# Software-pipelining of the attention phase: schedule of the q/k transposes, double-buffered product copies, and the VectorE product task split in two

A Trainium2 kernel in raw Bass, reviewed for correctness before it was run.

## The reference

~~~python
import numpy as np
import jax
import jax.numpy as jnp
def _softmax(x, axis=-1):
    return jax.nn.softmax(x, axis=axis)
def _gelu(x):
    return jax.nn.gelu(x, approximate=True)
def _silu(x):
    return jax.nn.silu(x)
def _sigmoid(x):
    return jax.nn.sigmoid(x)
def _layernorm(x, axis=-1, eps=1e-05):
    m = jnp.mean(x, axis=axis, keepdims=True)
    v = jnp.var(x, axis=axis, keepdims=True)
    return (x - m) / jnp.sqrt(v + eps)
def _scatter_add(tgt, idx, src, axis=0):
    return tgt.at[idx].add(src)
def _segment_sum(src, seg, n):
    return jax.ops.segment_sum(src, seg, n)
kernel_name = 'mk_adaln_ffn_d1_seqx_r4_beae27'
def setup_inputs(seed: int=0):
    np.random.seed(seed)
    _w = jnp.asarray
    def _rec_inputs():
        import jax
        import jax.numpy as jnp
        _rk = jax.random.key(seed)
        x = -0.0003929 + 0.9999 * jax.random.normal(jax.random.fold_in(_rk, 1), (8, 256, 512), jnp.float32)
        _lenS = 256 - jax.random.randint(jax.random.fold_in(_rk, 7), (8,), 0, max(1, 256 // 4) + 1, jnp.int32)
        _lenS2 = 256 - jax.random.randint(jax.random.fold_in(_rk, 8), (8,), 0, max(1, 256 // 4) + 1, jnp.int32)
        cond_2048 = 0.00782532 + 1.00527 * jax.random.normal(jax.random.fold_in(_rk, 11), (8, 512), jnp.float32)
        return (x, cond_2048)
    x, cond_2048 = _rec_inputs()
    def _L0_cond_setup():
        import jax, jax.numpy as jnp
        import numpy as np
        HEADS = 16
        EPS = 1e-06
        def _rms_norm(x, g):
            xf = x.astype(jnp.float32)
            y = xf * jax.lax.rsqrt(jnp.mean(xf * xf, axis=-1, keepdims=True) + EPS)
            return y.astype(x.dtype) * g
        key = jax.random.key(seed)
        ks = jax.random.split(key, 6)
        b, n, dim, emb_dim = (4, 512, 512, 512)
        d_head = dim // HEADS
        return {'x': jax.random.normal(ks[0], (b, n, dim), jnp.float32), 'emb': jax.random.normal(ks[1], (b, 1, emb_dim), jnp.float32), 'W_emb': jax.random.normal(ks[2], (emb_dim, 2 * dim), jnp.float32) * emb_dim ** (-0.5), 'b_emb': jnp.zeros((2 * dim,), jnp.float32), 'g_norm': jnp.ones((dim,), jnp.float32), 'W_qkv': jax.random.normal(ks[3], (dim, 3 * dim), jnp.float32) * dim ** (-0.5), 'g_q': jnp.ones((d_head,), jnp.float32), 'g_k': jnp.ones((d_head,), jnp.float32), 'W_out': jax.random.normal(ks[4], (dim, dim), jnp.float32) * dim ** (-0.5)}
    _L0_cond_all = _L0_cond_setup()
    _L0_cond_in = {k: v for k, v in _L0_cond_all.items() if k in ('W_emb', 'b_emb', 'g_norm', 'W_qkv', 'g_q', 'g_k', 'W_out')}
    del _L0_cond_all
    def _L0_ffn_setup():
        import jax, jax.numpy as jnp
        import numpy as np
        H = 512
        I = 256
        E = 32
        K = 4
        N_SHARED = 1
        EPS = 1e-06
        def _rmsnorm(x, w, eps=EPS):
            var = jnp.mean(jnp.square(x), axis=-1, keepdims=True)
            return x * jax.lax.rsqrt(var + eps) * w
        def _moe_core(x, gate_w, w13, w2):
            T = x.shape[0]
            N = T * K
            C = 2 * N // E
            logits = jnp.einsum('th,eh->te', x.astype(jnp.float32), gate_w.astype(jnp.float32))
            scores = jax.nn.softmax(logits, axis=-1)
            topk_w, topk_ids = jax.lax.top_k(scores, K)
            topk_w = topk_w / jnp.sum(topk_w, axis=-1, keepdims=True)
            flat_ids = topk_ids.reshape(-1)
            flat_w = topk_w.reshape(-1)
            order = jnp.argsort(flat_ids)
            sorted_eid = flat_ids[order]
            tok = order // K
            counts = jnp.zeros((E,), jnp.int32).at[flat_ids].add(1)
            starts = jnp.cumsum(counts) - counts
            pos = jnp.arange(N) - starts[sorted_eid]
            buf = jnp.zeros((E, C, x.shape[1]), x.dtype).at[sorted_eid, pos].set(x[tok], mode='drop')
            gu = jnp.einsum('ech,ehf->ecf', buf, w13)
            g, u = jnp.split(gu, 2, axis=-1)
            act = jax.nn.silu(g) * u
            eo = jnp.einsum('eci,eih->ech', act, w2)
            out_slots = eo[sorted_eid, pos]
            routed = jnp.zeros_like(x).at[tok].add(out_slots * flat_w[order][:, None])
            return routed
        key = jax.random.key(seed)
        ks = jax.random.split(key, 8)
        s = 1.0 / np.sqrt(H)
        si = 1.0 / np.sqrt(I)
        return {'hidden_states': jax.random.normal(ks[0], (1, 1024, H), jnp.float32), 'norm_w': jnp.ones((H,), jnp.float32), 'gate_w': jax.random.normal(ks[1], (E, H), jnp.float32) * s, 'w13': jax.random.normal(ks[2], (E, H, 2 * I), jnp.float32) * s, 'w2': jax.random.normal(ks[3], (E, I, H), jnp.float32) * si, 'shared_gate_w': jax.random.normal(ks[4], (H, I * N_SHARED), jnp.float32) * s, 'shared_up_w': jax.random.normal(ks[5], (H, I * N_SHARED), jnp.float32) * s, 'shared_down_w': jax.random.normal(ks[6], (I * N_SHARED, H), jnp.float32) * si}
    _L0_ffn_all = _L0_ffn_setup()
    _L0_ffn_in = {k: v for k, v in _L0_ffn_all.items() if k in ('norm_w', 'gate_w', 'w13', 'w2', 'shared_gate_w', 'shared_up_w', 'shared_down_w')}
    del _L0_ffn_all
    return {'x': x, 'cond_2048': cond_2048, 'L0_cond_W_emb': _L0_cond_in['W_emb'], 'L0_cond_b_emb': _L0_cond_in['b_emb'], 'L0_cond_g_norm': _L0_cond_in['g_norm'], 'L0_cond_W_qkv': _L0_cond_in['W_qkv'], 'L0_cond_g_q': _L0_cond_in['g_q'], 'L0_cond_g_k': _L0_cond_in['g_k'], 'L0_cond_W_out': _L0_cond_in['W_out'], 'L0_ffn_norm_w': _L0_ffn_in['norm_w'], 'L0_ffn_gate_w': _L0_ffn_in['gate_w'], 'L0_ffn_w13': _L0_ffn_in['w13'], 'L0_ffn_w2': _L0_ffn_in['w2'], 'L0_ffn_shared_gate_w': _L0_ffn_in['shared_gate_w'], 'L0_ffn_shared_up_w': _L0_ffn_in['shared_up_w'], 'L0_ffn_shared_down_w': _L0_ffn_in['shared_down_w']}
def reference(x, cond_2048, L0_cond_W_emb, L0_cond_b_emb, L0_cond_g_norm, L0_cond_W_qkv, L0_cond_g_q, L0_cond_g_k, L0_cond_W_out, L0_ffn_norm_w, L0_ffn_gate_w, L0_ffn_w13, L0_ffn_w2, L0_ffn_shared_gate_w, L0_ffn_shared_up_w, L0_ffn_shared_down_w):
    import jax
    import jax.numpy as jnp
    def _L0_cond_ref(x, emb, W_emb, b_emb, g_norm, W_qkv, g_q, g_k, W_out):
        import jax, jax.numpy as jnp
        import numpy as np
        HEADS = 16
        EPS = 1e-06
        def _rms_norm(x, g):
            xf = x.astype(jnp.float32)
            y = xf * jax.lax.rsqrt(jnp.mean(xf * xf, axis=-1, keepdims=True) + EPS)
            return y.astype(x.dtype) * g
        b, n, dim = x.shape
        h = HEADS
        d = dim // h
        scale_shift = emb @ W_emb + b_emb
        scale, shift = jnp.split(scale_shift, 2, axis=-1)
        xn = _rms_norm(x, g_norm) * (1.0 + scale) + shift
        qkv = xn @ W_qkv
        qkv = qkv.reshape(b, n, 3, h, d)
        q, k, v = jnp.moveaxis(qkv, 2, 0)
        q = jnp.swapaxes(q, 1, 2)
        k = jnp.swapaxes(k, 1, 2)
        v = jnp.swapaxes(v, 1, 2)
        q = _rms_norm(q, g_q)
        k = _rms_norm(k, g_k)
        logits = jnp.einsum('bhqd,bhkd->bhqk', q, k) * d ** (-0.5)
        attn = jax.nn.softmax(logits, axis=-1)
        o = jnp.einsum('bhqk,bhkd->bhqd', attn, v)
        o = jnp.swapaxes(o, 1, 2).reshape(b, n, dim)
        return o + o @ W_out
    def _L0_ffn_ref(hidden_states, norm_w, gate_w, w13, w2, shared_gate_w, shared_up_w, shared_down_w):
        import jax, jax.numpy as jnp
        import numpy as np
        H = 512
        I = 256
        E = 32
        K = 4
        N_SHARED = 1
        EPS = 1e-06
        def _rmsnorm(x, w, eps=EPS):
            var = jnp.mean(jnp.square(x), axis=-1, keepdims=True)
            return x * jax.lax.rsqrt(var + eps) * w
        def _moe_core(x, gate_w, w13, w2):
            T = x.shape[0]
            N = T * K
            C = 2 * N // E
            logits = jnp.einsum('th,eh->te', x.astype(jnp.float32), gate_w.astype(jnp.float32))
            scores = jax.nn.softmax(logits, axis=-1)
            topk_w, topk_ids = jax.lax.top_k(scores, K)
            topk_w = topk_w / jnp.sum(topk_w, axis=-1, keepdims=True)
            flat_ids = topk_ids.reshape(-1)
            flat_w = topk_w.reshape(-1)
            order = jnp.argsort(flat_ids)
            sorted_eid = flat_ids[order]
            tok = order // K
            counts = jnp.zeros((E,), jnp.int32).at[flat_ids].add(1)
            starts = jnp.cumsum(counts) - counts
            pos = jnp.arange(N) - starts[sorted_eid]
            buf = jnp.zeros((E, C, x.shape[1]), x.dtype).at[sorted_eid, pos].set(x[tok], mode='drop')
            gu = jnp.einsum('ech,ehf->ecf', buf, w13)
            g, u = jnp.split(gu, 2, axis=-1)
            act = jax.nn.silu(g) * u
            eo = jnp.einsum('eci,eih->ech', act, w2)
            out_slots = eo[sorted_eid, pos]
            routed = jnp.zeros_like(x).at[tok].add(out_slots * flat_w[order][:, None])
            return routed
        B, S, Hd = hidden_states.shape
        residual = hidden_states
        h = _rmsnorm(hidden_states, norm_w)
        x = h.reshape(-1, Hd)
        routed = _moe_core(x, gate_w, w13, w2)
        shared = jax.nn.silu(x @ shared_gate_w) * (x @ shared_up_w) @ shared_down_w
        out = residual + (routed + shared).reshape(B, S, Hd)
        return out
    x = x + _L0_ffn_ref(_L0_cond_ref(x, cond_2048[:, None, :], L0_cond_W_emb, L0_cond_b_emb, L0_cond_g_norm, L0_cond_W_qkv, L0_cond_g_q, L0_cond_g_k, L0_cond_W_out), L0_ffn_norm_w, L0_ffn_gate_w, L0_ffn_w13, L0_ffn_w2, L0_ffn_shared_gate_w, L0_ffn_shared_up_w, L0_ffn_shared_down_w)
    return x
_drawn_inputs = setup_inputs
def setup_inputs(seed=0):
    import zlib
    import numpy as np
    out = dict(_drawn_inputs(seed))
    spreads = {'L0_cond_b_emb': (0.0, 0.1),
     'L0_cond_g_norm': (1.0, 0.2),
     'L0_cond_g_q': (1.0, 0.2),
     'L0_cond_g_k': (1.0, 0.2),
     'L0_ffn_norm_w': (1.0, 0.2)}
    factors = {}
    for name, (base, spread) in spreads.items():
        noise = np.random.default_rng([zlib.crc32(name.encode()), seed]).standard_normal(out[name].shape)
        drawn = base * np.exp(spread * noise) if base else spread * noise
        out[name] = jnp.asarray(drawn.astype(out[name].dtype))
    for name, factor in factors.items():
        out[name] = (out[name] * factor).astype(out[name].dtype)
    return out
~~~

## The kernel before

This version passed the check below.

Parts that the change does not touch are left out, as marked.

~~~python
from contextlib import ExitStack
import concourse.bass as bass
from concourse import mybir
F32 = mybir.dt.float32
F32R = mybir.dt.float32r
I32 = mybir.dt.int32
U32 = mybir.dt.uint32
ALU = mybir.AluOpType
ACT = mybir.ActivationFunctionType
AX_X = mybir.AxisListType.X
P = 128
NB, SEQ, D = 8, 256, 512
KC = D // P
HEADS, DH = 16, 32
TPB = SEQ // P
NT = NB * TPB
NTOK = NB * SEQ
HPC = P // DH
HPU = 2
UNITS = HEADS // HPU
BLK = HPU * TPB
E, I, TOPK = 32, 256, 4
IC = I // P
CAP = 2 * NTOK * TOPK // E
CH = CAP // P
SH = NTOK // CAP
W1N, W2N = KC * 2 * I, IC * D
WN = W1N + W2N
WBUF = 3
OBUF = 4
FIRST, LAST, MID1, MID2 = range(OBUF)
PIECE = D
PIECES = WN // PIECE
PIECES1 = W1N // PIECE
EPS = 1e-6
SKIP = 1 << 20
BIG = [("op", -1, 0), ("op", -1, 1), ("k", 1, 0), ("q", 1, 0), ("k", 1, 1), ("q", 1, 1), ("v", 1, 0), ("v", 1, 1)]
SMALL = [
    [("qk", 0, 2, 0)],
    [("xT", 1, 1, 1)],
    [("qk", 0, 3, 0), ("nT", -1, 0, 1)],
    [("rt", -1, 0, 0), ("nT", -1, 1, 1)],
    [("rt", -1, 1, 0)],
    [],
    [("qk", 1, 0, 0)],
    [("qk", 1, 1, 0), ("xT", 2, 0, 1)],
]
XS = {0: (1, 1), 6: (2, 0)}
KQ_ORDER = {("k", 0): 0, ("q", 0): 1, ("k", 1): 2, ("q", 1): 3}
def exists(b, off, first, last, before_last):
    if off == -1:
        return not first
    if off == 1:
        return not last
    if off == 2:
        return not (last or before_last)
    return True
def two_before(tile, t):
    return tile if t == 0 else tile - 1
def head_of(u, a):
# ... lines 61 to 65 left out
def adaln_moe_kernel(nc, x, cond, W_emb, b_emb, g_norm, W_qkv, g_q, g_k, W_out, norm_w, gate_w, w13, w2,
                     w_gate, w_up, w_down, out):
    xn_d = nc.dram_tensor("xn_scratch", [NTOK, D], F32).ap()
    tab_d = nc.dram_tensor("slot_table", [E * CAP, 1], I32).ap()
    eo_d = nc.dram_tensor("expert_rows", [NTOK + E * CAP, D], F32).ap()
# ... lines 71 to 74 left out
    with ExitStack() as ctx:
        def sb(name, shape, dt=F32):
            return ctx.enter_context(nc.sbuf_tensor(name, shape, dt))
        def pb(name, shape):
            return ctx.enter_context(nc.psum_tensor(name, shape, F32))
        def sem(name):
            return ctx.enter_context(nc.semaphore(name))
# ... lines 82 to 95 left out
        ident = sb("ident", [P, P])
        tri = sb("tri", [P, P])
        ones = sb("ones", [P, P])
        iota_e = sb("iota_e", [P, E])
        tok_id = sb("tok_id", [P, NT], I32)
        zeros_f = sb("zeros_f", [P, 2, D])
        zeros_i = sb("zeros_i", [P, P], I32)
        xsq = sb("xsq", [P, D])
        ssx = sb("ssx", [P, 2])
        rsx = sb("rsx", [P, 2])
        sq = sb("sq", [P, D])
        ss = sb("ss", [P, HEADS])
        rs = sb("rs", [P, HEADS])
        eps_x, eps_h, eps_kq = sb("eps_x", [P, 1]), sb("eps_h", [P, 1]), sb("eps_kq", [P, HEADS])
        minus_half = sb("minus_half", [P, HEADS])
        kq_sb = sb("kq_sb", [P, D])
        nmax = sb("nmax", [P, 2, BLK])
        sums = sb("sums", [P, 2, BLK])
        rsums = sb("rsums", [P, 2, BLK])
        probs = sb("probs", [P, 2, BLK, SEQ])
        probsT = sb("probsT", [P, HPU, TPB, SEQ])
        oT = sb("oT", [P, TPB, KC, P])
        h_sb = sb("h_sb", [P, D])
        hsq = sb("hsq", [P, D])
        ssh = sb("ssh", [P, 2])
        rsh = sb("rsh", [P, 2])
        xn = sb("xn", [P, 2, D])
        xnT = sb("xnT", [P, KC, P])
        lg = sb("lg", [P, NT, E])
        top8 = sb("top8", [P, NT, 8])
        idx8 = sb("idx8", [P, NT, 8], U32)
        idxf = sb("idxf", [P, NT, TOPK])
        wexp = sb("wexp", [P, NT, TOPK])
        wsum = sb("wsum", [P, NT])
        wrec = sb("wrec", [P, NT])
# ... lines 131 to 159 left out
        def early(name, shape, dt=F32):
            return first_use.enter_context(nc.sbuf_tensor(name, shape, dt))
# ... lines 162 to 228 left out
        HI_PIECES = (range(0, 3), range(3, 4), range(4, PIECES))
        LO_PIECES = (range(0, 2), range(2, 4), range(4, PIECES))
        NO_PIECES = ((), (), ())
# ... lines 232 to 234 left out
        def _(sp):
# ... lines 236 to 314 left out
            def finish(i, more):
                for a in range(2):
                    sp.wait_ge(acc_done, 2 * i + a + 1)
                    sp.dma_start(out_t[2 * i + a], x_all[:, 2 * i + a, :]).then_inc(out_stored, 16)
                    if more:
                        load_shared(2 * i + 2 + a, a)
# ... lines 321 to 325 left out
        def _(pool):
            def pool_wait(sem, value):
                wait(pool, sem, value)
                if not isinstance(value, int):
# ... lines 330 to 337 left out
            pool.memset(minus_half[:, :], -0.5).then_inc(ident_raw, 1)
            pool_wait(ident_raw, 5)
            pool.affine_select(out=ident[:, :], in_=ident[:, :], compare_op=ALU.not_equal, fill=1.0, base=0,
                               pattern=[[-1, P]], channel_multiplier=1).then_inc(consts_ready, 1)
# ... lines 342 to 347 left out
            for i in range(HPC):
                pool.dma_start(gqk[i * DH:(i + 1) * DH, 0:1], g_q.rearrange("(p a) -> p a", a=1)).then_inc(small_loaded, 16)
                pool.dma_start(gqk[i * DH:(i + 1) * DH, 1:2], g_k.rearrange("(p a) -> p a", a=1)).then_inc(small_loaded, 16)
            pool.dma_start(nw[:, :], norm_w.rearrange("(a d) -> a d", a=1).to_broadcast([P, D])).then_inc(small_loaded, 16)
            pool.dma_start(gate_rows[:, :], gate_w).then_inc(gate_loaded, 16)
            pool_wait(zeros_set, 2)
            pool.dma_start(tab_d.rearrange("(p n) a -> p (n a)", p=P), zeros_i[:, :]).then_inc(table_cleared, 16)
            def rsqrt(out, squares, width, plus_eps, eps_added, done, n):
                pool_wait(done, n)
                pool.tensor_scalar(plus_eps[:, :], squares, width * EPS, None, ALU.add).then_inc(eps_added, 1)
                pool_wait(eps_added, n + 1)
                pool.tensor_tensor(out, plus_eps[:, :], minus_half[:, 0:plus_eps.shape[1]], ALU.pow).then_inc(done, 1)
            def input_rs(b, t):
                tile = TPB * b + t
                pool_wait(xsq_done, tile + 1)
                pool_wait(xs_ready, tile - 1)
                rsqrt(rsx[:, t:t + 1], ssx[:, t:t + 1], D, eps_x, x_eps, rsx_done, tile)
            def product_rs(kind, b, t):
                tile = TPB * b + t
                if kind == "op":
                    pool_wait(hsq_done, tile + 1)
                    pool_wait(xn_ready, two_before(tile, t))
                    rsqrt(rsh[:, t:t + 1], ssh[:, t:t + 1], D, eps_h, h_eps, rsh_done, tile)
                elif kind != "v":
                    n = n_kq(b) + KQ_ORDER[kind, t]
                    pool_wait(kq_ss, n + 1)
                    pool_wait(kq_hat, n)
                    rsqrt(rs[:, :], ss[:, :], DH, eps_kq, kq_eps, kq_rs, n)
            input_rs(0, 0)
            input_rs(0, 1)
            input_rs(1, 0)
            for kind, _, t in BIG[2:]:
                product_rs(kind, 0, t)
            def body(b, first, last, before_last):
                pool_wait(v_ready, TPB * (b + 1))
                pool_wait(pv_done, UNITS * b)
                pool.tensor_copy(v_sb[:, :, :], v_next[:, :, :]).then_inc(v_moved, 1)
                for u in range(UNITS):
                    if u in XS and exists(b, XS[u][0], first, last, before_last):
                        input_rs(b + XS[u][0], XS[u][1])
# ... lines 388 to 393 left out
            def shared_rows(j):
                for c in range(CH):
                    if not (isinstance(j, int) and j == 0):
                        pool_wait(xt_done, (j - 1) * CH + c + 1)
                    pool.dma_start(xrows[:, c, :], xn_t[j * CH + c]).then_inc(rows_in[c], 16)
            pool_wait(xn_stored, 16 * NT)
            shared_rows(0)
            shared_rows(1)
            pool_wait(scat_ready, 1)
            pool_wait(table_cleared, 16)
            GROUP = 4
            with pool.Fori(0, NT // GROUP) as i:
                pool.tensor_copy(scat_cur[:, :, :], scat_i[:, bass.ds(i * GROUP, GROUP), :]).then_inc(scat_copied, 1)
                pool.tensor_copy(tok_cur[:, :], tok_id[:, bass.ds(i * GROUP, GROUP)]).then_inc(scat_copied, 1)
                pool_wait(scat_copied, 2 * i + 2)
                for g in range(GROUP):
                    for k in range(TOPK):
                        pool.indirect_dma_start(
                            out=tab_d, out_offset=bass.IndirectOffsetOnAxis(ap=scat_cur[:, g, k:k + 1], axis=0),
                            in_=tok_cur[:, g:g + 1], in_offset=None,
                            bounds_check=E * CAP - 1, oob_is_err=False).then_inc(scattered, 16)
                pool_wait(scattered, 16 * GROUP * TOPK * (i + 1))
            pool.dma_start(tab_i[:, :], tab_d.rearrange("(p n) a -> p (n a)", p=P)).then_inc(tab_loaded, 16)
            shared_rows(2)
            shared_rows(3)
            def gather(e):
                for c in range(CH):
                    loads = SH + e if c < 2 or isinstance(e, int) else loads_of(pool, e - 1, c) + 1
                    pool_wait(rows_in[c], 16 * loads)
                pool.tensor_copy(idx_cur[:, :], idx_all[:, bass.ds(e * CH, CH)]).then_inc(idx_copied, 1)
                pool_wait(idx_copied, e + 1)
                if isinstance(e, int) and e == 0:
                    prev = (SH - 1) * CH - 1
# ... lines 427 to 430 left out
                def rows(c):
                    pool_wait(xt_done, (prev + c + 2) if c < 2 else before + 1)
                    pool.indirect_dma_start(
                        out=xrows[:, c, :], out_offset=None, in_=xn_d,
# ... lines 435 to 443 left out
                with pool.Else():
                    pass
            pool_wait(idx_ready, 1)
            pool_wait(meta_ready, 1)
            gather(0)
            with pool.Fori(1, E) as e:
                gather(e)
            pool_wait(eo_complete, 2)
            def gather_slots(i, a, tile):
                if i is not None:
                    pool_wait(acc_done, 2 * i + a + 1)
                pool.tensor_copy(slot_cur[:, a, :], slot_i[:, tile, :]).then_inc(slot_copied, 1)
                pool_wait(slot_copied, tile + 1)
                for k in range(TOPK):
                    pool.indirect_dma_start(
# ... lines 459 to 466 left out
        def _(pe):
# ... lines 468 to 483 left out
            def scores(b, u):
                n = UNITS * b + u
                wait(pe, qk_ready, KC * b + u // 2 + 1)
                wait(pe, exp_done, n - 1)
                for a in range(HPU):
# ... lines 489 to 493 left out
                mm.then_inc(scores_ready, 1)
            def small(task, b, u, in_loop=True):
                kind, off, t, bank = task
                tile = TPB * (b + off) + t
                n = UNITS * b + u
                if in_loop:
                    wait(pe, pT_sb0 if bank == 0 else pT_sb1, n + 1)
                if kind == "xT":
                    wait(pe, xs_ready, tile + 1)
                    transposes(psP[:, bank, :, :], xs[:, t, :]).then_inc(xT_ps, 1)
                if kind == "nT":
                    wait(pe, xn_ready, tile + 1)
                    transposes(psP[:, bank, :, :], xn[:, t, :]).then_inc(nT_ps, 1)
                if kind == "qk":
                    wait(pe, kq_hat, n_kq(b + off) + 4)
                    for i, m in enumerate((KQ_ORDER["q", 0], KQ_ORDER["q", 1], KQ_ORDER["k", 0], KQ_ORDER["k", 1])):
                        tr = pe.transpose(psP[:, bank, i, :], qk_hat[:, m, t * P:(t + 1) * P], ident[:, :])
# ... lines 511 to 521 left out
            def big(task, b, psF_free):
# ... lines 523 to 526 left out
                if kind == "op":
                    wait(pe, oT_ready, KC * (b + off + 1))
                    product(oT[:, t, :, :], wout).then_inc(h_ps, 1)
                else:
                    wait(pe, xT_sb, tile + 1)
                    j = "qkv".index(kind)
                    product(xmT[:, t, :, :], wqkv[:, :, j * D:(j + 1) * D]).then_inc(v_ps if kind == "v" else kq_ps, 1)
            def psF_copied(b, u, first, last):
                while True:
# ... lines 536 to 546 left out
                return kq_copied, n_kq(b) + KQ_ORDER[kind, t] + 1
            pe.wait_ge(ss_added, 1)
            pe.wait_ge(gateT_sb, 1)
            for t in range(TPB):
                small(("xT", 0, t, t), 0, 0, in_loop=False)
            pe.wait_ge(wqkv_loaded, 16)
            before = []
            for kind, _, t in BIG[2:]:
                big((kind, 0, t), 0, before)
                before = [copy_of(kind, 0, t)]
            small(("xT", 1, 0, 1), 0, 0, in_loop=False)
            small(("qk", 0, 0, 0), 0, 0, in_loop=False)
            pe.wait_ge(qk_ready, 1)
            small(("qk", 0, 1, 0), 0, 0, in_loop=False)
            pe.wait_ge(wout_ready, 1)
            def body(b, first, last, before_last):
                def transposed_probs(u):
                    n = UNITS * b + u
                    wait(pe, probs_ready, n + 1)
                    if u:
                        held = [(k, b + off, t) for k, off, t, _ in SMALL[u - 1] if exists(b, off, first, last, before_last)]
                    else:
                        held = [("qk", b, 1)] + ([] if last else [("xT", b + 1, 0)])
                    for kind, bb, t in held:
                        done = {"xT": xT_sb, "nT": nT_ready, "qk": qk_ready, "rt": lg_ready}[kind]
                        wait(pe, done, (KC if kind == "qk" else TPB) * bb + t + 1)
                    for a in range(HPU):
                        for t in range(TPB):
                            for c in range(TPB):
                                tr = pe.transpose(psP[:, a, c * TPB + t, :], probs[:, u % 2, a * TPB + t, c * P:(c + 1) * P], ident[:, :])
                    tr.then_inc(pT_ps, 1)
                def product_of(u):
                    if exists(b, BIG[u][1], first, last, before_last):
                        big(BIG[u], b, psF_copied(b, u, first, last))
                scores(b, 0)
# ... lines 582 to 698 left out
        def _(act):
            def input_square(b, t):
                tile = TPB * b + t
                wait(act, x_loaded, 16 * (b + 1))
                wait(act, rsx_done, tile - 1)
                wait(act, xsq_done, tile)
                act.activation(xsq[:, :], x_all[:, tile, :], ACT.Square, accum_out=ssx[:, t:t + 1]).then_inc(xsq_done, 1)
            def product_read(kind, b, t):
                tile = TPB * b + t
                if kind == "v":
                    wait(act, v_ps, tile + 1)
                    wait(act, v_moved, b)
                    act.activation(v_next[:, t, :], psF[:, :], ACT.Copy).then_inc(v_ready, 1)
                elif kind == "op":
                    wait(act, h_ps, tile + 1)
                    wait(act, xn_ready, tile)
                    act.activation(h_sb[:, :], psF[:, :], ACT.Copy).then_inc(h_copied, 1)
                    wait(act, h_copied, tile + 1)
                    wait(act, rsh_done, two_before(tile, t))
                    wait(act, hsq_done, tile)
                    act.activation(hsq[:, :], h_sb[:, :], ACT.Square, accum_out=ssh[:, t:t + 1]).then_inc(hsq_done, 1)
                else:
                    n = n_kq(b) + KQ_ORDER[kind, t]
                    wait(act, kq_ps, n + 1)
                    wait(act, kq_hat, n)
                    act.activation(kq_sb[:, :], psF[:, :], ACT.Copy).then_inc(kq_copied, 1)
                    wait(act, kq_copied, n + 1)
                    wait(act, kq_ss, n)
                    act.activation(sq[:, :], kq_sb[:, :], ACT.Square).then_inc(kq_sq, 1)
            def small_read(kind, b, t, bank):
                tile = TPB * b + t
                if kind == "nT":
                    wait(act, nT_ps, tile + 1)
                    act.activation(xnT[:, :, :], psP[:, bank, :, :], ACT.Copy).then_inc(nT_ready, 1)
                if kind == "qk":
                    wait(act, qk_ps, KC * b + t + 1)
                    act.activation(qT[:, :, t, :], psP[:, bank, 0:TPB, :], ACT.Copy, scale=gqk[:, 2:3])
                    act.activation(kT[:, t, :, :], psP[:, bank, TPB:2 * TPB, :], ACT.Copy).then_inc(qk_ready, 1)
            input_square(0, 0)
            input_square(0, 1)
            act.wait_ge(embT_ps, 1)
            act.activation(embT[:, :, :], psP[:, 0, :, 0:NB], ACT.Copy).then_inc(embT_sb, 1)
            act.wait_ge(gateT_ps, 1)
            act.activation(gateT[:, :, :], psP[:, 1, :, 0:E], ACT.Copy).then_inc(gateT_sb, 1)
            input_square(1, 0)
            act.wait_ge(gqk_ready, 1)
            for kind, _, t in BIG[2:]:
                product_read(kind, 0, t)
            small_read("qk", 0, 0, 0)
            small_read("qk", 0, 1, 0)
            def body(b, first, last, before_last):
                def exps(u):
                    n = UNITS * b + u
                    wait(act, max_ready, n + 1)
                    wait(act, pT_ps, n - 1)
                    wait(act, sums_read, n - 1)
                    for i in range(BLK):
                        ex = act.activation(probs[:, u % 2, i, :], psS[:, u % 2, i // TPB, i % TPB, :], ACT.Exp,
                                            bias=nmax[:, u % 2, i:i + 1], accum_out=sums[:, u % 2, i:i + 1])
                    ex.then_inc(exp_done, 1)
                def probs_read(u):
                    wait(act, pT_ps, UNITS * b + u + 1)
                    act.activation(probsT[:, 1, :, :].rearrange("p c n -> p (c n)"),
                                   psP[:, 1, :, :].rearrange("p c n -> p (c n)"), ACT.Copy).then_inc(pT_sb1, 1)
                def product_task(u):
                    kind, off, t = BIG[u]
                    if exists(b, off, first, last, before_last):
# ... lines 766 to 787 left out
            def weights_hi(f, i):
                raw, hi, _ = piece_of(f, i)
                act.activation(hi, raw, ACT.Copy).then_inc(w_hi, 1)
            batches(act, body)
            for t in range(TPB):
# ... lines 793 to 797 left out
            def rows_hi(k):
                act.wait_ge(xt_done, k + 1)
                act.activation(xT_hi[:, :, :], psXT, ACT.Copy).then_inc(xhi_done, 1)
            def out_rows(k, buf, stored):
                act.wait_ge(g2_done, k + 1)
                wait(act, orow_stored[buf], 16 * stored)
                act.activation(orow[:, buf, :], psG2, ACT.Copy).then_inc(orow_ready, 1)
            def front(k, more=True, split=None, pieces=()):
                act.wait_ge(g1_done, k + 1)
# ... lines 807 to 811 left out
            def back(k, k_before, buf, stored, split=None, pieces=()):
                if buf is not None:
                    out_rows(k_before, buf, stored)
                act.wait_ge(ht_done, k + 1)
                act.activation(hidT_hi[:, :, :], psHT, ACT.Copy).then_inc(hhi_done, 1)
                for i in pieces:
                    weights_hi(split, i)
# ... lines 819 to 861 left out
            act.wait_ge(meta_ready, 1)
            front(SH * CH)
            with act.Fori(0, E - 1) as e:
                expert(e, False)
            expert(E - 1, True)
        @block.vector
        def _(dve):
            def input_scale(b, t):
                tile = TPB * b + t
                wait(dve, rsx_done, tile + 1)
                wait(dve, xT_ps, tile - 1)
                dve.tensor_scalar(xs[:, t, :], x_all[:, tile, :], rsx[:, t:t + 1], None, ALU.mult).then_inc(xs_ready, 1)
            def product_read(kind, b, t):
                tile = TPB * b + t
                if kind == "op":
                    wait(dve, h_copied, tile + 1)
                    dve.tensor_tensor(x_all[:, tile, :], h_sb[:, :], x_all[:, tile, :], ALU.add).then_inc(h_added, 1)
                    wait(dve, rsh_done, tile + 1)
                    wait(dve, xn_free, two_before(tile, t))
                    wait(dve, nT_ps, two_before(tile, t))
                    dve.scalar_tensor_tensor(out=xn[:, t, :], in0=h_sb[:, :], scalar=rsh[:, t:t + 1], in1=nw[:, :],
                                             op0=ALU.mult, op1=ALU.mult).then_inc(xn_ready, 1)
                elif kind != "v":
                    m = KQ_ORDER[kind, t]
                    n = n_kq(b) + m
                    wait(dve, kq_sq, n + 1)
                    wait(dve, kq_rs, n)
                    dve.reduce_sum(ss[:, :], sq[:, :].rearrange("p (h d) -> p h d", d=DH), AX_X).then_inc(kq_ss, 1)
                    wait(dve, kq_rs, n + 1)
                    wait(dve, qk_ps, KC * b)
                    dve.tensor_tensor(qk_hat[:, m, :].rearrange("p (h d) -> p h d", d=DH),
                                      kq_sb[:, :].rearrange("p (h d) -> p h d", d=DH),
                                      rs[:, :].unsqueeze(2).to_broadcast([P, HEADS, DH]), ALU.mult).then_inc(kq_hat, 1)
            def small_read(kind, b, t, bank):
                tile = TPB * b + t
                if kind == "xT":
                    wait(dve, xT_ps, tile + 1)
                    for k in range(KC):
                        ts = dve.tensor_scalar(xmT[:, t, k, :], psP[:, bank, k, :], scale_m[:, b, k:k + 1],
                                               shift_m[:, b, k:k + 1], ALU.mult, ALU.add)
                    ts.then_inc(xT_sb, 1)
                if kind == "rt":
                    wait(dve, rt_ps, tile + 1)
                    dve.tensor_copy(lg[:, tile, :], psP[:, bank, 0, 0:E]).then_inc(lg_ready, 1)
            input_scale(0, 0)
# ... lines 907 to 909 left out
            dve.tensor_tensor(ss_emb[:, :, :], psF[:, 0:2 * KC * NB].rearrange("p (j b) -> p j b", b=NB),
                              bemb[:, :].unsqueeze(2).to_broadcast([P, 2 * KC, NB]), ALU.add).then_inc(ss_added, 1)
            dve.tensor_scalar(gnorm[:, :], gnorm[:, :], float(D) ** 0.5, None, ALU.mult).then_inc(mod_step, 1)
            dve.wait_ge(ss_added, 1)
            dve.wait_ge(mod_step, 1)
            dve.scalar_tensor_tensor(out=scale_m[:, :, :], in0=ss_emb[:, 0:KC, :].rearrange("p k b -> p b k"), scalar=1.0,
                                     in1=gnorm[:, :].unsqueeze(1).to_broadcast([P, NB, KC]),
                                     op0=ALU.add, op1=ALU.mult).then_inc(mod_ready, 1)
            dve.tensor_copy(shift_m[:, :, :], ss_emb[:, KC:2 * KC, :].rearrange("p k b -> p b k")).then_inc(mod_ready, 1)
            dve.tensor_scalar(nw[:, :], nw[:, :], float(D) ** 0.5, None, ALU.mult).then_inc(nw_ready, 1)
            dve.scalar_tensor_tensor(out=gqk[:, 2:3], in0=gqk[:, 0:1], scalar=float(DH) ** 0.5, in1=gqk[:, 1:2],
                                     op0=ALU.mult, op1=ALU.mult).then_inc(gqk_ready, 1)
            dve.wait_ge(mod_ready, 2)
            dve.wait_ge(nw_ready, 1)
            small_read("xT", 0, 0, 0)
            small_read("xT", 0, 1, 1)
            input_scale(1, 0)
            for kind, _, t in BIG[2:]:
                product_read(kind, 0, t)
            small_read("xT", 1, 0, 1)
            dve.wait_ge(wout_loaded, 16)
            dve.wait_ge(consts_ready, 2)
            for k in range(KC):
                tt = dve.tensor_tensor(wout[:, k, k * P:(k + 1) * P], wout[:, k, k * P:(k + 1) * P], ident[:, :], ALU.add)
            tt.then_inc(wout_ready, 1)
            def body(b, first, last, before_last):
                def row_max(u):
                    n = UNITS * b + u
                    wait(dve, scores_ready, n + 1)
                    wait(dve, exp_done, n - 1)
                    dve.tensor_reduce(nmax[:, u % 2, :].rearrange("p (a t) -> p a t", a=HPU), psS[:, u % 2, :, :, :],
                                      AX_X, ALU.max, negate=True).then_inc(max_ready, 1)
                def normalise(u):
                    n = UNITS * b + u
                    wait(dve, exp_done, n + 1)
                    wait(dve, probs_ready, n - 1)
                    dve.reciprocal(rsums[:, u % 2, :], sums[:, u % 2, :]).then_inc(sums_read, 1)
                    wait(dve, sums_read, n + 1)
                    for i in range(BLK):
                        ts = dve.tensor_scalar(probs[:, u % 2, i, :], probs[:, u % 2, i, :], rsums[:, u % 2, i:i + 1], None, ALU.mult)
                    ts.then_inc(probs_ready, 1)
                def probs_read(u):
                    wait(dve, pT_ps, UNITS * b + u + 1)
                    dve.tensor_copy(probsT[:, 0, :, :].rearrange("p c n -> p (c n)"),
                                    psP[:, 0, :, :].rearrange("p c n -> p (c n)")).then_inc(pT_sb0, 1)
                def product_task(u):
                    if u < 0:
                        return
                    kind, off, t = BIG[u]
                    if exists(b, off, first, last, before_last):
                        product_read(kind, b + off, t)
                row_max(0)
                normalise(0)
                for u in range(UNITS):
                    n = UNITS * b + u
                    if u:
                        probs_read(u)
                    if u + 1 < UNITS:
                        row_max(u + 1)
                    product_task(u - 1)
                    if u + 1 < UNITS:
                        normalise(u + 1)
                    if not u:
                        probs_read(u)
                    for kind, off, t, bank in SMALL[u]:
                        if exists(b, off, first, last, before_last):
                            small_read(kind, b + off, t, bank)
                    if u % 2:
                        wait(dve, pv_done, n + 1)
                        dve.tensor_copy(oT[:, :, u // 2, :], psO[:, 0:SEQ].rearrange("p (t n) -> p t n", n=P)).then_inc(oT_ready, 1)
                    if last and u < PIECES:
                        weights_lo(0, u)
                    if u in XS and exists(b, XS[u][0], first, last, before_last):
                        input_scale(b + XS[u][0], XS[u][1])
            def weights_lo(f, i):
                raw, hi, lo = piece_of(f, i)
                dve.wait_ge(w_hi, PIECES * f + i + 1)
                dve.tensor_tensor(lo, raw, hi, ALU.subtract).then_inc(w_split, 1)
            batches(dve, body)
            for t in range(TPB):
                product_read("op", NB - 1, t)
            for t in range(TPB):
                small_read("rt", NB - 1, t, 0)
            def hidden(k):
                wait(dve, sg_ready, k + 1)
                dve.tensor_tensor(hid[:, :], psG1[:, I:2 * I], sg[:, :], ALU.mult).then_inc(hid_ready, 1)
            def rows_lo(k):
                dve.wait_ge(xhi_done, k + 1)
                dve.tensor_tensor(xT_lo[:, :, :], psXT, xT_hi[:, :, :], ALU.subtract).then_inc(xTs_ready, 1)
            def front(k, more=True, split=None, pieces=()):
                hidden(k)
                if more:
                    rows_lo(k + 1)
# ... lines 1003 to 1026 left out
            dve.wait_ge(rt_step, 3)
            dve.reduce_sum(mask[:, :, :], onehot[:, :, :, :].rearrange("p t k e -> p t e k"), AX_X).then_inc(mask_ready, 1)
            dve.memset(carry[:, 0, :], 0.0).then_inc(rt_step, 1)
            rows_lo(0)
# ... lines 1031 to 1034 left out
            for t in range(NT):
                dve.wait_ge(rt_step, 4 + t)
                dve.tensor_tensor(carry[:, t + 1, :], carry[:, t, :], psO[:, t * E:(t + 1) * E], ALU.add).then_inc(rt_step, 1)
            done = 4 + NT
            dve.wait_ge(rt_step, done)
            dve.tensor_tensor(pos[:, :, :], psF[:, :].rearrange("p (t e) -> p t e", e=E), carry[:, 0:NT, :], ALU.add).then_inc(rt_step, 1)
            dve.wait_ge(rt_step, done + 1)
            dve.tensor_tensor(onehot[:, :, :, :], onehot[:, :, :, :], pos[:, :, :].unsqueeze(2).to_broadcast([P, NT, TOPK, E]),
                              ALU.mult).then_inc(rt_step, 1)
            dve.wait_ge(rt_step, done + 2)
            dve.reduce_sum(posk[:, :, :], onehot[:, :, :, :], AX_X).then_inc(rt_step, 1)
            dve.wait_ge(rt_step, done + 3)
            dve.tensor_scalar(over[:, :, :], posk[:, :, :], float(CAP), float(SKIP), ALU.is_ge, ALU.mult).then_inc(rt_step, 1)
            dve.tensor_scalar(posk[:, :, :], posk[:, :, :], float(CAP - 1), None, ALU.min).then_inc(rt_step, 1)
            dve.wait_ge(rt_step, done + 5)
            dve.scalar_tensor_tensor(out=slot[:, :, :], in0=idxf[:, :, :], scalar=float(CAP), in1=posk[:, :, :],
                                     op0=ALU.mult, op1=ALU.add).then_inc(rt_step, 1)
            dve.wait_ge(rt_step, done + 6)
            dve.tensor_tensor(scat_i[:, :, :], slot[:, :, :], over[:, :, :], ALU.add).then_inc(scat_ready, 1)
            dve.tensor_scalar(slot_i[:, :, :], slot[:, :, :], float(NTOK), None, ALU.add).then_inc(slots_ready, 1)
            total = carry[0:1, NT, :]
            dve.tensor_scalar(cnt[:, 0, 0, :], total, float(2 * P), None, ALU.is_gt).then_inc(cnt_step, 1)
            dve.tensor_scalar(cnt[:, 0, 1, :], total, float(3 * P), None, ALU.is_gt).then_inc(cnt_step, 1)
            dve.wait_ge(cnt_step, 2)
            dve.tensor_tensor(cnt_sum[:, 0, :], cnt[:, 0, 0, :], cnt[:, 0, 1, :], ALU.add).then_inc(cnt_step, 1)
            src, dst, spare, done = cnt[:, 0, :, :], cnt[:, 1, :, :], cnt[:, 2, :, :], 3
            sh = 1
            while sh < E:
                dve.wait_ge(cnt_step, done)
                dve.tensor_copy(dst[:, :, 0:sh], src[:, :, 0:sh]).then_inc(cnt_step, 1)
                dve.tensor_tensor(dst[:, :, sh:E], src[:, :, sh:E], src[:, :, 0:E - sh], ALU.add).then_inc(cnt_step, 1)
                done += 2
                src, dst, spare = dst, spare, src
                sh *= 2
            dve.wait_ge(cnt_step, done)
            dve.tensor_scalar(meta_f[:, :, 1], cnt_sum[:, 0, :], 1.0, None, ALU.add).then_inc(cnt_step, 1)
            dve.tensor_scalar(meta_f[:, :, 2:4].rearrange("p e k -> p k e"), src, float(SH - 1), None, ALU.add).then_inc(cnt_step, 1)
            dve.tensor_tensor(cnt_sum[:, 1, :], src[:, 0, :], src[:, 1, :], ALU.add).then_inc(cnt_step, 1)
            dve.wait_ge(cnt_step, done + 3)
            dve.scalar_tensor_tensor(out=cnt_sum[:, 1, :], in0=iota_e[0:1, :], scalar=2.0, in1=cnt_sum[:, 1, :],
                                     op0=ALU.mult, op1=ALU.add).then_inc(cnt_step, 1)
            dve.wait_ge(cnt_step, done + 4)
            dve.scalar_tensor_tensor(out=meta_f[:, :, 0], in0=cnt_sum[:, 1, :], scalar=float(SH * CH - 1), in1=cnt_sum[:, 0, :],
                                     op0=ALU.add, op1=ALU.subtract).then_inc(cnt_step, 1)
            dve.wait_ge(cnt_step, done + 5)
            dve.tensor_copy(meta[:, :, :], meta_f[:, :, :]).then_inc(meta_ready, 1)
            dve.wait_ge(wexp_done, 1)
            dve.reduce_sum(wsum[:, :], wexp[:, :, :], AX_X).then_inc(w_step, 1)
            dve.wait_ge(w_step, 1)
            dve.reciprocal(wrec[:, :], wsum[:, :]).then_inc(w_step, 1)
# ... lines 1085 to 1136 left out
_INS = ["x", "cond_2048", "L0_cond_W_emb", "L0_cond_b_emb", "L0_cond_g_norm", "L0_cond_W_qkv", "L0_cond_g_q", "L0_cond_g_k",
        "L0_cond_W_out", "L0_ffn_norm_w", "L0_ffn_gate_w", "L0_ffn_w13", "L0_ffn_w2", "L0_ffn_shared_gate_w",
        "L0_ffn_shared_up_w", "L0_ffn_shared_down_w"]
def kernel(**inputs):
# ... lines 1141 to 1145 left out
    for name in _INS:
        a = np.ascontiguousarray(inputs[name])
        arrays[f"in_{name}"] = a
        args.append(nc.dram_tensor(f"in_{name}", a.shape, mybir.dt.from_np(a.dtype), kind="ExternalInput").ap())
    out = nc.dram_tensor("out_rows", (NB, SEQ, D), F32, kind="ExternalOutput").ap()
# ... lines 1151 to 1154 left out
~~~

## The change

The change takes waiting out of the per-unit critical path of the attention loop. Copies of the projection products (`kq_sb`, `h_sb`) and the q/k inverse norms (`rs`) get two slots; with two slots for the copies, ScalarE can run one product further ahead of VectorE. VectorE's product work becomes `product_sums`, issued early in a unit, and `product_scale`, issued at the unit's end after the softmax work. The q/k transposes move to where they are needed: chunk 0 of the next batch in unit 7, and chunks 1, 2 and 3 of the current batch in units 0, 1 and 2.

~~~diff
--- before.py
+++ after.py
@@ -35,16 +35,16 @@
 EPS = 1e-6
 SKIP = 1 << 20
 BIG = [("op", -1, 0), ("op", -1, 1), ("k", 1, 0), ("q", 1, 0), ("k", 1, 1), ("q", 1, 1), ("v", 1, 0), ("v", 1, 1)]
 SMALL = [
-    [("qk", 0, 2, 0)],
-    [("xT", 1, 1, 1)],
+    [("qk", 0, 1, 0)],
+    [("qk", 0, 2, 0), ("xT", 1, 1, 1)],
     [("qk", 0, 3, 0), ("nT", -1, 0, 1)],
     [("rt", -1, 0, 0), ("nT", -1, 1, 1)],
     [("rt", -1, 1, 0)],
     [],
-    [("qk", 1, 0, 0)],
-    [("qk", 1, 1, 0), ("xT", 2, 0, 1)],
+    [],
+    [("qk", 1, 0, 0), ("xT", 2, 0, 1)],
 ]
 XS = {0: (1, 1), 6: (2, 0)}
 KQ_ORDER = {("k", 0): 0, ("q", 0): 1, ("k", 1): 2, ("q", 1): 3}
 def exists(b, off, first, last, before_last):
@@ -104,19 +104,19 @@
         ssx = sb("ssx", [P, 2])
         rsx = sb("rsx", [P, 2])
         sq = sb("sq", [P, D])
         ss = sb("ss", [P, HEADS])
-        rs = sb("rs", [P, HEADS])
+        rs = sb("rs", [P, 2, HEADS])
         eps_x, eps_h, eps_kq = sb("eps_x", [P, 1]), sb("eps_h", [P, 1]), sb("eps_kq", [P, HEADS])
         minus_half = sb("minus_half", [P, HEADS])
-        kq_sb = sb("kq_sb", [P, D])
+        kq_sb = sb("kq_sb", [P, 2, D])
         nmax = sb("nmax", [P, 2, BLK])
         sums = sb("sums", [P, 2, BLK])
         rsums = sb("rsums", [P, 2, BLK])
         probs = sb("probs", [P, 2, BLK, SEQ])
         probsT = sb("probsT", [P, HPU, TPB, SEQ])
         oT = sb("oT", [P, TPB, KC, P])
-        h_sb = sb("h_sb", [P, D])
+        h_sb = sb("h_sb", [P, 2, D])
         hsq = sb("hsq", [P, D])
         ssh = sb("ssh", [P, 2])
         rsh = sb("rsh", [P, 2])
         xn = sb("xn", [P, 2, D])
@@ -368,12 +368,13 @@
                     pool_wait(hsq_done, tile + 1)
                     pool_wait(xn_ready, two_before(tile, t))
                     rsqrt(rsh[:, t:t + 1], ssh[:, t:t + 1], D, eps_h, h_eps, rsh_done, tile)
                 elif kind != "v":
-                    n = n_kq(b) + KQ_ORDER[kind, t]
+                    m = KQ_ORDER[kind, t]
+                    n = n_kq(b) + m
                     pool_wait(kq_ss, n + 1)
-                    pool_wait(kq_hat, n)
-                    rsqrt(rs[:, :], ss[:, :], DH, eps_kq, kq_eps, kq_rs, n)
+                    pool_wait(kq_hat, n - 1)
+                    rsqrt(rs[:, m % 2, :], ss[:, :], DH, eps_kq, kq_eps, kq_rs, n)
             input_rs(0, 0)
             input_rs(0, 1)
             input_rs(1, 0)
             for kind, _, t in BIG[2:]:
@@ -555,19 +556,17 @@
                 big((kind, 0, t), 0, before)
                 before = [copy_of(kind, 0, t)]
             small(("xT", 1, 0, 1), 0, 0, in_loop=False)
             small(("qk", 0, 0, 0), 0, 0, in_loop=False)
-            pe.wait_ge(qk_ready, 1)
-            small(("qk", 0, 1, 0), 0, 0, in_loop=False)
             pe.wait_ge(wout_ready, 1)
             def body(b, first, last, before_last):
                 def transposed_probs(u):
                     n = UNITS * b + u
                     wait(pe, probs_ready, n + 1)
                     if u:
                         held = [(k, b + off, t) for k, off, t, _ in SMALL[u - 1] if exists(b, off, first, last, before_last)]
                     else:
-                        held = [("qk", b, 1)] + ([] if last else [("xT", b + 1, 0)])
+                        held = [("qk", b, 0)] + ([] if last else [("xT", b + 1, 0)])
                     for kind, bb, t in held:
                         done = {"xT": xT_sb, "nT": nT_ready, "qk": qk_ready, "rt": lg_ready}[kind]
                         wait(pe, done, (KC if kind == "qk" else TPB) * bb + t + 1)
                     for a in range(HPU):
@@ -710,22 +709,23 @@
                     wait(act, v_moved, b)
                     act.activation(v_next[:, t, :], psF[:, :], ACT.Copy).then_inc(v_ready, 1)
                 elif kind == "op":
                     wait(act, h_ps, tile + 1)
-                    wait(act, xn_ready, tile)
-                    act.activation(h_sb[:, :], psF[:, :], ACT.Copy).then_inc(h_copied, 1)
+                    wait(act, xn_ready, two_before(tile, t))
+                    act.activation(h_sb[:, t, :], psF[:, :], ACT.Copy).then_inc(h_copied, 1)
                     wait(act, h_copied, tile + 1)
                     wait(act, rsh_done, two_before(tile, t))
                     wait(act, hsq_done, tile)
-                    act.activation(hsq[:, :], h_sb[:, :], ACT.Square, accum_out=ssh[:, t:t + 1]).then_inc(hsq_done, 1)
+                    act.activation(hsq[:, :], h_sb[:, t, :], ACT.Square, accum_out=ssh[:, t:t + 1]).then_inc(hsq_done, 1)
                 else:
-                    n = n_kq(b) + KQ_ORDER[kind, t]
+                    m = KQ_ORDER[kind, t]
+                    n = n_kq(b) + m
                     wait(act, kq_ps, n + 1)
-                    wait(act, kq_hat, n)
-                    act.activation(kq_sb[:, :], psF[:, :], ACT.Copy).then_inc(kq_copied, 1)
+                    wait(act, kq_hat, n - 1)
+                    act.activation(kq_sb[:, m % 2, :], psF[:, :], ACT.Copy).then_inc(kq_copied, 1)
                     wait(act, kq_copied, n + 1)
                     wait(act, kq_ss, n)
-                    act.activation(sq[:, :], kq_sb[:, :], ACT.Square).then_inc(kq_sq, 1)
+                    act.activation(sq[:, :], kq_sb[:, m % 2, :], ACT.Square).then_inc(kq_sq, 1)
             def small_read(kind, b, t, bank):
                 tile = TPB * b + t
                 if kind == "nT":
                     wait(act, nT_ps, tile + 1)
@@ -744,9 +744,8 @@
             act.wait_ge(gqk_ready, 1)
             for kind, _, t in BIG[2:]:
                 product_read(kind, 0, t)
             small_read("qk", 0, 0, 0)
-            small_read("qk", 0, 1, 0)
             def body(b, first, last, before_last):
                 def exps(u):
                     n = UNITS * b + u
                     wait(act, max_ready, n + 1)
@@ -870,29 +869,34 @@
                 tile = TPB * b + t
                 wait(dve, rsx_done, tile + 1)
                 wait(dve, xT_ps, tile - 1)
                 dve.tensor_scalar(xs[:, t, :], x_all[:, tile, :], rsx[:, t:t + 1], None, ALU.mult).then_inc(xs_ready, 1)
-            def product_read(kind, b, t):
+            def product_sums(kind, b, t):
                 tile = TPB * b + t
                 if kind == "op":
                     wait(dve, h_copied, tile + 1)
-                    dve.tensor_tensor(x_all[:, tile, :], h_sb[:, :], x_all[:, tile, :], ALU.add).then_inc(h_added, 1)
+                    dve.tensor_tensor(x_all[:, tile, :], h_sb[:, t, :], x_all[:, tile, :], ALU.add).then_inc(h_added, 1)
+                elif kind != "v":
+                    n = n_kq(b) + KQ_ORDER[kind, t]
+                    wait(dve, kq_sq, n + 1)
+                    wait(dve, kq_rs, n)
+                    dve.reduce_sum(ss[:, :], sq[:, :].rearrange("p (h d) -> p h d", d=DH), AX_X).then_inc(kq_ss, 1)
+            def product_scale(kind, b, t):
+                tile = TPB * b + t
+                if kind == "op":
                     wait(dve, rsh_done, tile + 1)
                     wait(dve, xn_free, two_before(tile, t))
                     wait(dve, nT_ps, two_before(tile, t))
-                    dve.scalar_tensor_tensor(out=xn[:, t, :], in0=h_sb[:, :], scalar=rsh[:, t:t + 1], in1=nw[:, :],
+                    dve.scalar_tensor_tensor(out=xn[:, t, :], in0=h_sb[:, t, :], scalar=rsh[:, t:t + 1], in1=nw[:, :],
                                              op0=ALU.mult, op1=ALU.mult).then_inc(xn_ready, 1)
                 elif kind != "v":
                     m = KQ_ORDER[kind, t]
                     n = n_kq(b) + m
-                    wait(dve, kq_sq, n + 1)
-                    wait(dve, kq_rs, n)
-                    dve.reduce_sum(ss[:, :], sq[:, :].rearrange("p (h d) -> p h d", d=DH), AX_X).then_inc(kq_ss, 1)
                     wait(dve, kq_rs, n + 1)
                     wait(dve, qk_ps, KC * b)
                     dve.tensor_tensor(qk_hat[:, m, :].rearrange("p (h d) -> p h d", d=DH),
-                                      kq_sb[:, :].rearrange("p (h d) -> p h d", d=DH),
-                                      rs[:, :].unsqueeze(2).to_broadcast([P, HEADS, DH]), ALU.mult).then_inc(kq_hat, 1)
+                                      kq_sb[:, m % 2, :].rearrange("p (h d) -> p h d", d=DH),
+                                      rs[:, m % 2, :].unsqueeze(2).to_broadcast([P, HEADS, DH]), ALU.mult).then_inc(kq_hat, 1)
             def small_read(kind, b, t, bank):
                 tile = TPB * b + t
                 if kind == "xT":
                     wait(dve, xT_ps, tile + 1)
@@ -924,9 +928,10 @@
             small_read("xT", 0, 0, 0)
             small_read("xT", 0, 1, 1)
             input_scale(1, 0)
             for kind, _, t in BIG[2:]:
-                product_read(kind, 0, t)
+                product_sums(kind, 0, t)
+                product_scale(kind, 0, t)
             small_read("xT", 1, 0, 1)
             dve.wait_ge(wout_loaded, 16)
             dve.wait_ge(consts_ready, 2)
             for k in range(KC):
@@ -951,23 +956,23 @@
                 def probs_read(u):
                     wait(dve, pT_ps, UNITS * b + u + 1)
                     dve.tensor_copy(probsT[:, 0, :, :].rearrange("p c n -> p (c n)"),
                                     psP[:, 0, :, :].rearrange("p c n -> p (c n)")).then_inc(pT_sb0, 1)
-                def product_task(u):
+                def product_task(do, u):
                     if u < 0:
                         return
                     kind, off, t = BIG[u]
                     if exists(b, off, first, last, before_last):
-                        product_read(kind, b + off, t)
+                        do(kind, b + off, t)
                 row_max(0)
                 normalise(0)
                 for u in range(UNITS):
                     n = UNITS * b + u
                     if u:
                         probs_read(u)
                     if u + 1 < UNITS:
                         row_max(u + 1)
-                    product_task(u - 1)
+                    product_task(product_sums, u - 1)
                     if u + 1 < UNITS:
                         normalise(u + 1)
                     if not u:
                         probs_read(u)
@@ -978,17 +983,19 @@
                         wait(dve, pv_done, n + 1)
                         dve.tensor_copy(oT[:, :, u // 2, :], psO[:, 0:SEQ].rearrange("p (t n) -> p t n", n=P)).then_inc(oT_ready, 1)
                     if last and u < PIECES:
                         weights_lo(0, u)
+                    product_task(product_scale, u - 1)
                     if u in XS and exists(b, XS[u][0], first, last, before_last):
                         input_scale(b + XS[u][0], XS[u][1])
             def weights_lo(f, i):
                 raw, hi, lo = piece_of(f, i)
                 dve.wait_ge(w_hi, PIECES * f + i + 1)
                 dve.tensor_tensor(lo, raw, hi, ALU.subtract).then_inc(w_split, 1)
             batches(dve, body)
             for t in range(TPB):
-                product_read("op", NB - 1, t)
+                product_sums("op", NB - 1, t)
+                product_scale("op", NB - 1, t)
             for t in range(TPB):
                 small_read("rt", NB - 1, t, 0)
             def hidden(k):
                 wait(dve, sg_ready, k + 1)
~~~

## The check

The check is the build for the chip, then a run in the instruction-level simulator with its race detector on. The run must end, and the outputs must be finite and agree with the reference within bounds. The ways it can end:

A. it passes
B. a data race: two accesses to the same memory (SBUF, PSUM or DRAM) that nothing orders, a PSUM bank conflict among them
C. a semaphore race: a wait that different increments can meet, or an increment or clear that is not ordered with a wait and can change what the wait sees
D. deadlock or hang: instructions wait on each other for ever, whether the build finds the cycle, the simulator stops, or the run times out
E. NaN or inf turns up in an output or on the way
F. wrong values: finite, but they differ from the reference by more than the check allows
G. a read of memory that was never written or still holds another tile's data, or an access out of bounds
H. the build refuses the kernel: no space, an operand or instruction that the hardware rules do not allow, or a check of the builder such as low-precision accumulation
I. the chip stops the program with an error

## The review, before the run

**Slots of `kq_sb` and `rs`.** Products arrive as k0, q0, k1, q1, so m is 0 to 3. With four per batch, the slot `m % 2` follows the parity of n.
- ScalarE overwrites the slot of product n-2 after `wait(act, kq_hat, n - 1)`, which means hats 0 to n-2 are done. That is the last VectorE reader. Its own Square of n-2 is implied through `kq_sq`.
- GpSimd waits `pool_wait(kq_hat, n - 1)` before writing `rs[:, m % 2, :]`. The same count covers the reader.
- At n = 0 the target is -1. Existing waits such as `xs_ready, tile - 1` already pass that.

**Buffers still single.**
- `sq` is guarded by `wait(act, kq_ss, n)`.
- `ss` is guarded by `wait(dve, kq_rs, n)`.
- `eps_kq` is guarded by `pool_wait(done, n)` inside `rsqrt`.
- `product_sums` of one task never overtakes `product_scale` of the task before it, because the sums and the scale of each task both stand in the same unit.

**`h_sb`.** The wait is now `xn_ready >= two_before(tile, t)`. For tiles 2b and 2b+1 this is 2b, so every tile of the previous batch has been scaled, including the last user of slot t. The residual add precedes the scale on VectorE. `hsq` and `ssh` keep their waits.

**psP banks.**
- No unit puts two tasks on one bank: unit 1 has qk on 0 and xT on 1, and unit 7 likewise.
- `transposed_probs(u)` builds `held` from the new `SMALL[u - 1]`. For u = 0 the list is now `("qk", b, 0)` plus xT(b+1, 0), matching unit 7 of the previous body and the shortened prologue.
- The `qk_ready` target for qk(b, t) is 4b+t+1, and the reads occur in that order.

**`qT`, `kT`, `qk_hat`.**
- Scores of unit u need chunk u//2. Chunk 1 (unit 0) is first needed by scores(2), chunk 2 (unit 1) by scores(4), chunk 3 (unit 2) by scores(6).
- `scores(b, 0)` opens the body and VectorE calls `row_max(u + 1)` in unit u, so scores(2) belongs to unit 1.
- Overwriting chunk 0 in unit 7 follows scores(1). Overwriting chunk 1 in the next unit 0 follows scores(3) of the old batch.
- `qk_hat` is first rewritten at the end of VectorE unit 3 behind `wait(dve, qk_ps, KC * b)`. The fourth transpose is in unit 2.

**Deadlock from the later `product_scale`.** The result of task u-1 now appears at the end of unit u, after `normalise`, the oT copy and `weights_lo`.
- nT(0) in unit 2 needs scale(0), at the end of unit 1. nT(1) in unit 3 needs scale(1), at the end of unit 2.
- qk(b+1, 0) in unit 7 needs scale(5), at the end of unit 6. Leaving it in unit 6 would have been tighter.
- ScalarE's product u waits for hat u-2, at the end of VectorE unit u-1. The old wait needed VectorE to be inside unit u.
- In the last batch, `weights_lo(0, 1)` precedes scale(0). ScalarE's copy of op tile 1 no longer waits for that scale, so the cycle through `weights_hi` is absent.
- `input_scale` sits behind scale(5) in unit 6. That waits only for `kq_rs`, whose inputs VectorE has already produced.

**Semaphores.** Each changed wait watches a counter raised by one engine, in order. No increment was lost: four `qk_ps` and four `qk_ready` per batch still, with batch 0 getting one in the prologue and three in its body.

**Shapes and numerics.** Integer slot indices leave `[P, D]` and `[P, HEADS]` operands. The arithmetic is unchanged.

**Least trust.** SBUF space grows by 2 KiB for `kq_sb`, 2 KiB for `h_sb` and 64 B for `rs` per partition. The Trainium skill's SBUF page gives about 208 KiB usable. The phase-scoped `early` allocations suggest that space is managed closely, and the total is not visible. Next comes the position of PE's scores(u+1) and small tasks, which the excerpt omits.

A 82, B 4, C 1, D 5, E 1, F 2, G 1, H 4, I 0

Forecast: A

## The result

The version passed the check.

## Which parts matter

Each of these was run through the same check:

- the change without its part at lines 118 to 569 (from `h_sb = sb("h_sb", [P, D])`) of the kernel before: was refused by the build ("AssertionError: tensor_tensor free size mismatch: AP[0] has 32 elements per partition, AP[1] has 16 elements per partition /   line 325, in adaln_moe_kernel: @block.gpsimd /   line 380, in _: product_rs(kind, 0, t)")
- the change without its part at lines 714 to 748 (from `wait(act, xn_ready, tile)`) of the kernel before: was refused by the build ("AssertionError: activation free size mismatch: AP[0] has 1024 elements per partition, AP[1] has 512 elements per partition /   line 1158, in kernel: adaln_moe_kernel(nc, *args, out) /   line 697, in adaln_moe_kernel: @block.scalar")

## Why

The run passed, so the new slots, counts and schedule agree with each other. These are the places where a slip was most likely.

**Two slots for `kq_sb` and `rs`.** Products come as k0, q0, k1, q1 with m from 0 to 3, four to a batch, so slot `m % 2` is the parity of n. Before product n is copied, ScalarE runs `wait(act, kq_hat, n - 1)`. That count means hats 0 to n-2 are done, and hat n-2 is the last reader of the slot. GpSimd's `pool_wait(kq_hat, n - 1)` protects `rs` in the same way. Loosening these waits while keeping one slot would have let ScalarE write over `kq_sb` while VectorE still had to read it (not run). `sq`, `ss` and `eps_kq` keep one slot and keep their strict waits, `kq_ss, n`, `kq_rs, n` and `pool_wait(done, n)`.

**Two slots for `h_sb`.** The wait became `wait(act, xn_ready, two_before(tile, t))`. For tiles 2b and 2b+1 that is 2b, so both tiles of the batch before have been scaled and slot t is free.

**The later scale.** VectorE now scales task u-1 at the end of unit u, after `normalise`, the oT copy and, in the last batch, `weights_lo(0, u)`. Scale(0) therefore stands at the end of unit 1.
- The old wait `xn_ready, tile` would have held ScalarE's copy of op tile 1 until that point.
- VectorE reaches scale(0) only after `weights_lo(0, 1)`, which waits for `w_hi` 2 from ScalarE. If ScalarE's second `weights_hi` stands after the copy in its code, the two engines would wait on each other (not run; that order is in lines left out).
- With the new wait the copy no longer waits on `xn_ready` for scale(0), so this loop cannot form. The `n - 1` count gives the q/k products the same room.

**The q/k transposes.** Chunk 0 of the next batch is in unit 7 and waits for `kq_hat` at `n_kq(b + off) + 4`. The fourth hat is scale(5), at the end of VectorE's unit 6. Chunks 1, 2 and 3 are in units 0, 1 and 2, and scores first need them at u = 2, 4 and 6. `qk_hat` is first rewritten by scale(2) in unit 3, behind `wait(dve, qk_ps, KC * b)` called with the next batch's index, so all four transposes have read it.

**The `held` list at u = 0.** It could not stay `("qk", b, 1)`; it became `("qk", b, 0)`.
- With `("qk", b, 1)`, the waiter would be `transposed_probs(0)`, asking for `qk_ready` 4b+2.
- The holder would be TensorE's own task of unit 0, which waits for `pT_sb0` at n+1 and so comes after those transposes.
- TensorE would wait for itself (not run).

**Space.** `kq_sb` and `h_sb` each add 2 KiB per partition and `rs` adds 64 bytes. The build accepted this.

**The runs with a part left out.** Both were refused on operand sizes. The first kept the doubled `rs` but not the new index: the output of the power had 2 x 16 = 32 elements against 16. In the second, a doubled buffer of 1024 elements met a 512-element PSUM tile; in code order the first such copy is the prologue's write of `kq_sb`.

These refusals show that declarations and indices must change together. They stop before any instruction runs, so they do not test the loosened waits, the `held` list or the task order. The explanation of those rests on the code and the one pass.

## On a chip

No chip run is shown, so correctness on silicon and any gain in time stay open. The Trainium skill's SBUF page says that a VectorE instruction with two SBUF inputs contends with a GpSimd instruction that reads SBUF, so part of the overlap meant here could be lost to blocking.

## The review in hindsight

The forecast was right. The step that decided it was turning each loosened wait into a statement about which reader has finished: "which means hats 0 to n-2 are done", and the matching count of 2b for `h_sb`. The review then placed scales 0, 1 and 5 at the end of their units and compared them with the transposes that read their results, and compared ScalarE's loosened waits with the later scales, which answered the deadlock question for those waits.

One step claimed more than it showed. The review says "the cycle through `weights_hi` is absent" without saying that ScalarE's position for `weights_hi` in the loop is in lines left out. What the visible lines prove is narrower and sufficient for that loop: ScalarE's copy of op tile 1 no longer waits on `xn_ready` for scale(0). The review's "That waits only for `kq_rs`", about scale(5), also leaves out `wait(dve, qk_ps, KC * b)`; scale(2) has already waited for the same count in unit 3, so the conclusion stands. Its place of least trust, SBUF space, was settled by the build.

## What to carry to other kernels

When a buffer gains a second slot and its wait is relaxed by one, write out which readers, on every engine, the new count proves finished, and check that every scratch buffer left single still has a wait that covers it. When work moves later in a loop, list what now stands before it on that engine and check that none of it waits for an instruction that itself depends on the moved work, directly or through its engine's program order. Change a tile's shape, every index into it and every bookkeeping list of pending tasks together; here the build refused both versions that had the shape without all the indices.
